# A change to a kernel

A Trainium2 kernel in raw Bass. Each change is traced through the code before it is run; then its result is given, and at the end why.

## The inputs

From the reference program:

~~~python
kernel_name = 'mk_adaln_d2_jaxref_r8_8c3f34'
~~~

The reference program's inputs, by name, type and shape:

~~~text
L0_attn_x: float32 [1, 2048, 128]
L0_attn_Wq: float32 [128, 128]
L0_attn_bq: float32 [128]
L0_attn_Wk: float32 [128, 128]
L0_attn_bk: float32 [128]
L0_attn_Wv: float32 [128, 128]
L0_attn_bv: float32 [128]
L0_ffn_cn_w1: float32 [128, 128]
L0_ffn_cn_b1: float32 [128]
L0_ffn_cn_w2: float32 [128, 64]
L0_ffn_cn_b2: float32 [64]
L0_ffn_cn_w3: float32 [64, 32]
L0_ffn_cn_b3: float32 [32]
L0_ffn_cn_w4: float32 [32, 1]
L0_ffn_cn_b4: float32 [1]
L0_ffn_gc_w1: float32 [128, 64]
L0_ffn_gc_b1: float32 [64]
L0_ffn_gc_w2: float32 [64, 32]
L0_ffn_gc_b2: float32 [32]
L0_ffn_gc_w3: float32 [32, 1]
L0_ffn_gc_b3: float32 [1]
L0_ffn_adaptive_range: float32 [1]
L0_c: float32 [1, 128]
L0_wmod: float32 [128, 768]
L1_attn_W_qkv: float32 [128, 384]
L1_attn_b_qkv: float32 [384]
L1_attn_W_proj: float32 [128, 128]
L1_attn_b_proj: float32 [128]
L1_ffn_w_router: float32 [8, 128]
L1_ffn_w_fc: float32 [8, 64, 128]
L1_ffn_w_proj: float32 [8, 128, 64]
L1_c: float32 [1, 128]
L1_wmod: float32 [128, 768]
~~~

## The kernel

This version passes the check below. Parts that the changes do not touch are left out, as marked.

~~~python
from contextlib import ExitStack
import concourse.bass as bass
from concourse import mybir
P = 128
C = 512
TPC = C // P
ALU = mybir.AluOpType
ACT = mybir.ActivationFunctionType
AX = mybir.AxisListType
F32 = mybir.dt.float32
BF16 = mybir.dt.bfloat16
LN_EPS = 1e-5
GATE_FLOOR = 0.25
MASKED = -1e30
CYCLES = 3
# ... lines 16 to 21 left out
def build(nc, x, Wq, bq, Wk, bk, Wv, bv, cn_w1, cn_b1, cn_w2, cn_b2, cn_w3, cn_b3, cn_w4, cn_b4,
          gc_w1, gc_b1, gc_w2, gc_b2, gc_w3, gc_b3, adaptive_range, c0, wmod0,
          W_qkv, b_qkv, W_proj, b_proj, w_router, w_fc, w_proj, c1, wmod1, out):
    _, S, D = x.shape
    T = S // P
    G = S // C
# ... lines 28 to 31 left out
    with ExitStack() as ctx:
        def sb(name, shape, dt=F32):
            return ctx.enter_context(nc.sbuf_tensor(name, shape, dt))
        def sem(name):
            return ctx.enter_context(nc.semaphore(name))
        xres = sb("xres", [P, T, D])
        ybuf = sb("ybuf", [P, 3, S])
        yT = ybuf[:, 0, :]
        yT_last = ybuf[:, 2, :]
        hT = ybuf[:, 1, :]
        kT = ybuf[:, 2, :]
# ... lines 43 to 135 left out
        mult = sb("mult", [P, S], BF16)
# ... lines 137 to 141 left out
        rsum1 = sb("rsum1", [P, 2])
        rinv1 = sb("rinv1", [P, TPC])
        attended = sb("attended", [P, TPC, D])
        vT = qT
        q1T = qT
        a1 = scores[:, 0, :].rearrange("p (r u t) -> p r u t", r=2, u=2)
        th = scores[:, 1, :].rearrange("p (r u t) -> p r u t", r=2, u=2)
        cpl = band[:, 0:2, :].rearrange("p b t -> p (b t)").bitcast(F32).rearrange("p (r u t) -> p r u t", r=2, u=2)
        gain = band[:, 2:4, :].rearrange("p b t -> p (b t)").bitcast(F32).rearrange("p (r u t) -> p r u t", r=2, u=2)
        loss = sign[:, 0, :, :].rearrange("p b t -> p (b t)").bitcast(F32).rearrange("p (r u t) -> p r u t", r=2, u=2)
        a2 = sb("a2", [P, 2, C])
        a3 = sb("a3", [2 * H3, 2, C])
        warm = sb("warm", [P, 1])
        lg = sb("lg", [P, T, EXPERTS])
        lgmax = sb("lgmax", [P, T])
        ranked = sb("ranked", [P, T, EXPERTS])
        best = sb("best", [P, T])
        onehot = sb("onehot", [P, T, EXPERTS], BF16)
        ohT = sb("ohT", [EXPERTS, S], BF16)
        relu_h = [scores[:, 0, i * C:(i + 1) * C] for i in range(3)]
        lrelu2 = [scores[:, 0, 3 * C:4 * C], scores[:, 1, 0:C]]
        picked = [scores[:, 1, i * C:(i + 1) * C] for i in range(1, 4)]
        probs0 = [probs[:, 0, :], probs[:, 1, :], scores[:, 0, :]]
        act2 = probs[:, :, :].rearrange("p b (c t) -> p b c t", c=TPC)
        sc4 = ctx.enter_context(nc.psum_tensor("sc4", [P, 4, C], F32))
        turn2 = ctx.enter_context(nc.psum_tensor("turn2", [P, 2, C], F32))
        b6 = ctx.enter_context(nc.psum_tensor("b6", [P, C], F32))
        b7 = ctx.enter_context(nc.psum_tensor("b7", [P, C], F32))
        bank = [sc4[:, i, :] for i in range(4)] + [turn2[:, i, :] for i in range(2)] + [b6[:, :], b7[:, :]]
        oh_ps = [bank[0].bitcast(BF16), bank[1].bitcast(BF16)]
        ld_x = [sem(f"ld_x{g}") for g in range(G)]
        ld_attn0 = sem("ld_attn0")
        ld_bias0 = sem("ld_bias0")
        ld_c = sem("ld_c")
        ld_wmod = [sem(f"ld_wmod{n}") for n in range(3)]
        ld_ffn0 = sem("ld_ffn0")
        ld_l1 = sem("ld_l1")
        ld_moe = sem("ld_moe")
        pool_chain = sem("pool_chain")
        ident_ready = sem("ident_ready")
        causal_ready = sem("causal_ready")
        consts_ready = sem("consts_ready")
        tanh_c_ready = sem("tanh_c_ready")
        silu_ready = sem("silu_ready")
        w0T_psum = sem("w0T_psum")
        w0T_ready = sem("w0T_ready")
        mod_psum = sem("mod_psum")
        mod_fetched = sem("mod_fetched")
        mod_ready = sem("mod_ready")
        w1T_psum = sem("w1T_psum")
        wv1T_ready = sem("wv1T_ready")
        wmoe_ready = sem("wmoe_ready")
        wvp_psum = sem("wvp_psum")
        wvp_ready = sem("wvp_ready")
        dve_chain = sem("dve_chain")
        ffn_w_ready = sem("ffn_w_ready")
        bias_row_ready = sem("bias_row_ready")
        stats_ready = sem("stats_ready")
        rstd_ready = sem("rstd_ready")
        norm_ready = sem("norm_ready")
        side_psum = sem("side_psum")
        side_ready = sem("side_ready")
        lnT_psum = sem("lnT_psum")
        lnT_ready = sem("lnT_ready")
        kv_psum = sem("kv_psum")
        kv_ready = sem("kv_ready")
        res_biased = sem("res_biased")
        score_psum = sem("score_psum")
        negmax_ready = sem("negmax_ready")
        exp_done = sem("exp_done")
        pT_psum = sem("pT_psum")
        pT_ready = sem("pT_ready")
        attn_psum = sem("attn_psum")
        attn_added = sem("attn_added")
        h1_psum = [sem(f"h1_psum{r}") for r in range(2)]
        h1_ready = [sem(f"h1_ready{r}") for r in range(2)]
        h2_psum = [sem(f"h2_psum{r}") for r in range(2)]
        h2_ready = [sem(f"h2_ready{r}") for r in range(2)]
        h3_psum = [sem(f"h3_psum{r}") for r in range(2)]
        h3_ready = [sem(f"h3_ready{r}") for r in range(2)]
# ... lines 222 to 227 stand in the diff
        gc_psum = sem("gc_psum")
        gc_ready = sem("gc_ready")
        cpl_ready = sem("cpl_ready")
        res_saved = sem("res_saved")
        gain_ready = sem("gain_ready")
        ffnT_psum = sem("ffnT_psum")
        q1_ready = sem("q1_ready")
        bn_done = sem("bn_done")
        s1_psum = sem("s1_psum")
        s1_ready = sem("s1_ready")
        signs_ready = sem("signs_ready")
        max1_ready = sem("max1_ready")
        bands_done = sem("bands_done")
        exp1_done = sem("exp1_done")
        p1T_psum = sem("p1T_psum")
        p1T_ready = sem("p1T_ready")
        attn1_psum = sem("attn1_psum")
        attn1_added = sem("attn1_added")
        lg_psum = sem("lg_psum")
        onehot_ready = sem("onehot_ready")
        ohT_psum = sem("ohT_psum")
        ohT_ready = sem("ohT_ready")
        fc_psum = sem("fc_psum")
        mask_psum = sem("mask_psum")
        relu_ready = sem("relu_ready")
        picked_ready = sem("picked_ready")
        act_ready = sem("act_ready")
        moe_psum = sem("moe_psum")
        out_ready = sem("out_ready")
        stored = sem("stored")
        def nchunks(i):
            return (i + TPC) // TPC
        def first_chunk(i):
            return sum(nchunks(j) for j in range(i))
        def width(i, c):
            return min(C, (i + 1) * P - c * C)
        SRING = 4
        REST = ((0, 3), (0, 4), (0, 5), (1, 0), (1, 1), (1, 3), (1, 4))
        KV_JOBS = (("k", 0, 2), ("v", 0, 3), ("q", 0, 0), ("k", 1, 1), ("v", 1, 2), ("k", 2, 3), ("k", 3, 4),
                   ("v", 2, 5), ("v", 3, 4), ("q", 1, 7), ("q", 2, 6), ("q", 3, 7))
        HALF = 2 * C
        HALVES = S // HALF
        TWIST_BANK = (6, 5, 7, 1)
        CONTEXT_BANK = 7
        FFN_OUT_BANK = (0, 1, 4, 5)
        LAST_LN_BANK = [bank[b] for b in (0, 2, 3, 7)]
        LOGIT_BANK = 1
        FC_BANK = (2, 3, 6)
        OUT_BANK = (4, 7)
        PICK_BANK = (0, 5)
        ONEHOT_PARTS = ((0, 8), (8, 12), (12, 16))
        def onehot_psum(h):
            a, b = ONEHOT_PARTS[h]
            at = (0, 2 * P, 2 * P)[h]
            return oh_ps[min(h, 1)][0:EXPERTS, at:at + (b - a) * P]
        QKV_JOBS = 4 * G
        def chunk_of(r, u):
            return 2 * (1 - r) + u
        def tiles_ahead(i):
            if i + 2 < 2 * TPC:
                return [i + 2]
            return [i + 1] if 2 * TPC <= i + 1 < T else []
        SIDE_STEPS = QKV_JOBS + G - 1 - 5
        def side_bank(j):
            return bank[4 + j] if j < 4 else bank[4]
        x_t = x.rearrange("a (t p) d -> p (a t) d", p=P)
        out_t = out.rearrange("a (t p) d -> p (a t) d", p=P)
        def col(w):
            return w.rearrange("(p a) -> p a", a=1)
        block = ctx.enter_context(nc.Block())
        @block.sync
        def _(sp):
            sp.dma_start(xres[:, 0:TPC, :], x_t[:, 0:TPC, :]).then_inc(ld_x[0], 16)
            sp.dma_start(wmod[:, 0, 0:3 * P], wmod0[:, 0:3 * P]).then_inc(ld_wmod[0], 16)
            for n, w in enumerate((Wq, Wk, Wv)):
                sp.dma_start(wqkv0_raw[:, n, :], w).then_inc(ld_attn0, 16)
            for g in range(1, G):
                sp.dma_start(xres[:, g * TPC:(g + 1) * TPC, :],
                             x_t[:, g * TPC:(g + 1) * TPC, :]).then_inc(ld_x[g], 16)
                if g == 1:
                    sp.dma_start(wmod[:, 0, 3 * P:6 * P], wmod0[:, 3 * P:6 * P]).then_inc(ld_wmod[1], 16)
                    sp.dma_start(wmod[:, 1, :], wmod1).then_inc(ld_wmod[2], 16)
            sp.dma_start(wqkv1[:, :, :], W_qkv.rearrange("d (n e) -> d n e", n=3)).then_inc(ld_l1, 16)
            sp.dma_start(wproj1[:, :], W_proj).then_inc(ld_l1, 16)
            sp.dma_start(bproj_row[:, :], b_proj.partition_broadcast(P)).then_inc(ld_l1, 16)
            for n in range(3):
                sp.dma_start(bqkv1[:, n:n + 1], col(b_qkv[n * P:(n + 1) * P])).then_inc(ld_l1, 16)
            sp.dma_start(wr_raw[:, :], w_router).then_inc(ld_moe, 16)
            for c in range(TPC):
                sp.dma_start(wfc_raw[:, c, :],
                             w_fc[2 * c:2 * c + 2, :, :].rearrange("u h d -> (u h) d")).then_inc(ld_moe, 16)
            sp.dma_start(wpr_raw[:, :, :], w_proj.rearrange("e d h -> d e h")).then_inc(ld_moe, 16)
            for dst, src in ((w1s[:, :], cn_w1), (w2s[:, :], cn_w2), (g1s[:, :], gc_w1), (g2s[:, :], gc_w2),
                             (g3s[:, :], gc_w3), (w4s[0:H3, :], cn_w4), (w4s[H3:2 * H3, :], cn_w4),
                             (cb1[:, :], col(cn_b1)), (cb2[0:H2, :], col(cn_b2)), (cb2[H2:P, :], col(cn_b2)),
                             (cb3[0:H3, :], col(cn_b3)), (cb3[H3:2 * H3, :], col(cn_b3)),
                             (cb4[:, :], cn_b4.partition_broadcast(P)), (gb1s[:, :], col(gc_b1)),
                             (gb2s[:, :], col(gc_b2)), (gb3s[:, :], gc_b3.partition_broadcast(P)),
                             (arange[:, :], adaptive_range.partition_broadcast(P))):
                sp.dma_start(dst, src).then_inc(ld_ffn0, 16)
            sp.wait_ge(consts_ready, 1)
            for u in range(2):
                sp.dma_start(w3s[u * H2:(u + 1) * H2, u * H3:(u + 1) * H3], cn_w3).then_inc(ld_ffn0, 16)
            for g in range(G):
                sp.wait_ge(out_ready, g + 1)
                sp.dma_start(out_t[:, g * TPC:(g + 1) * TPC, :],
                             xres[:, g * TPC:(g + 1) * TPC, :]).then_inc(stored, 16)
            sp.wait_ge(stored, 16 * G)
        FFN_LOADS = 19
        @block.gpsimd
        def _(pool):
            pool.memset(ident[:, :], 0.0)
            pool.memset(ones[:, :], 1.0)
            pool.memset(edge_bias[:, 0:1], -BAND_EDGES[2])
            pool.memset(edge_bias[:, 1:2], -BAND_EDGES[3])
            pool.memset(epsilon[:, :], LN_EPS)
            pool.memset(minus_unit[:, :], -BAND_UNIT * SCALE1)
            pool.memset(neghalf[:, :], -0.5).then_inc(pool_chain, 1)
            pool.wait_ge(pool_chain, 1)
            pool.affine_select(out=ident[:, :], in_=ident[:, :], compare_op=ALU.not_equal, fill=1.0,
                               base=0, pattern=[[-1, P]], channel_multiplier=1).then_inc(ident_ready, 1)
            pool.memset(causal[:, :], 0.0)
            pool.memset(identb[:, :], 0.0).then_inc(pool_chain, 1)
            pool.wait_ge(pool_chain, 2)
            pool.affine_select(out=identb[:, :], in_=identb[:, :], compare_op=ALU.not_equal, fill=1.0,
                               base=0, pattern=[[-1, P]], channel_multiplier=1)
            pool.affine_select(out=causal[:, :], in_=causal[:, :], compare_op=ALU.is_ge, fill=MASKED,
                               base=0, pattern=[[-1, P]], channel_multiplier=1).then_inc(causal_ready, 1)
            def ln_rstd(ph, g):
                n = ph * G + g
# ... lines 358 to 364 stand in the diff
            pool.memset(w3s[:, :], 0.0)
            pool.memset(twist[:, :], 0.0)
            for e in range(EXPERTS):
                pool.memset(tie_rank[:, :, e:e + 1], float(EXPERTS - e))
            pool.memset(expert_sel[:, :, :, :], 0.0).then_inc(pool_chain, 1)
            pool.wait_ge(pool_chain, 3 + G)
            for j0, src, sgn in ((0, 64, 1.0), (32, 96, -1.0), (64, 0, -1.0), (96, 32, 1.0)):
                pool.affine_select(out=twist[:, j0:j0 + 32], in_=twist[:, j0:j0 + 32],
                                   compare_op=ALU.not_equal, fill=sgn, base=-src,
                                   pattern=[[-1, 32]], channel_multiplier=1)
            pool.affine_select(out=expert_sel[:, :, :, :], in_=expert_sel[:, :, :, :],
                               compare_op=ALU.not_equal, fill=1.0, base=0,
                               pattern=[[-2, TPC], [-1, 2], [0, 64]],
                               channel_multiplier=1).then_inc(consts_ready, 1)
            pool.wait_ge(bias_row_ready, 1)
            for g in range(G):
                pool.wait_ge(norm_ready, g + 1)
                pool.tensor_tensor(xres[:, g * TPC:(g + 1) * TPC, :], xres[:, g * TPC:(g + 1) * TPC, :],
                                   add0_row[:, :].unsqueeze(1).to_broadcast([P, TPC, P]),
# ... lines 384 to 389 stand in the diff
                pool.tensor_copy(qbuf[:, u, :], q1T[:, bass.ds(j * P, P)]).then_inc(q1_ready, 1)
            def next_query(j, u):
                pool.wait_ge(s1_psum, (j - 1) * HALVES)
                place_query(j, u)
            def last_rstd(g):
# ... lines 395 to 401 stand in the diff
            place_query(0, 0)
            place_query(1, 1)
            pool.wait_ge(wvp_ready, 1)
            for g in range(G):
                pool.wait_ge(norm_ready, 2 * G + g + 1)
                pool.tensor_tensor(xres[:, g * TPC:(g + 1) * TPC, :], xres[:, g * TPC:(g + 1) * TPC, :],
                                   add1_row[:, :].unsqueeze(1).to_broadcast([P, TPC, P]),
                                   ALU.add).then_inc(res_biased, 1)
            def negate_max(j, u):
                pool.wait_ge(max1_ready, j + 1)
                pool.tensor_tensor(negmax1[:, u:u + 1], max1[:, u:u + 1], minus_unit[:, :], ALU.mult)\
                  .then_inc(bands_done, 1)
            next_query(2, 0)
            negate_max(0, 0)
            next_query(3, 1)
            negate_max(1, 1)
            pool.wait_ge(kv_ready, len(KV_JOBS))
            next_query(4, 0)
            negate_max(2, 0)
            with pool.Fori(0, G - 2) as g:
                for t in range(TPC):
                    next_query(g * TPC + (t + 5), (t + 1) % 2)
                    if t == TPC - 1:
                        last_rstd(g)
                    negate_max(g * TPC + (t + 3), (t + 1) % 2)
            for j in range(T - 5, T):
                if j + 2 < T:
                    next_query(j + 2, j % 2)
                if j == T - 2:
                    last_rstd(G - 2)
                negate_max(j, j % 2)
            last_rstd(G - 1)
        @block.scalar
        def _(act):
            act.dma_start(c_col[:, 0:1], c0.rearrange("a p -> p a")).then_inc(ld_c, 16)
            act.dma_start(c_col[:, 1:2], c1.rearrange("a p -> p a")).then_inc(ld_c, 16)
            act.dma_start(bqk0[:, 0:1], col(bq)).then_inc(ld_bias0, 16)
            act.dma_start(bqk0[:, 1:2], col(bk)).then_inc(ld_bias0, 16)
            act.dma_start(bv_row[:, :], bv.partition_broadcast(P)).then_inc(ld_bias0, 16)
            act.wait_ge(ident_ready, 1)
            nc.scalar.activation(warm[:, :], ones[:, 0:1], ACT.Tanh)
            act.wait_ge(ld_c, 32)
            nc.scalar.activation(tanh_c[:, :], c_col[:, :], ACT.Tanh, scale=0.5).then_inc(tanh_c_ready, 1)
            act.wait_ge(w0T_psum, 1)
            nc.scalar.activation(wqkvT0[:, 0:2, :], bank[0].rearrange("p (n e) -> p n e", n=4)[:, 0:2, :],
                                 ACT.Copy).then_inc(w0T_ready, 1)
            def affine(dst, g, src, layer, shift, scale):
                return nc.scalar.activation(dst[:, g * C:(g + 1) * C], src, ACT.Identity,
                                            bias=modc[:, layer, shift:shift + 1],
                                            scale=modp[:, layer, scale:scale + 1])
            def fetch_side(j):
                act.wait_ge(side_psum, j + 1)
                g, what, src = j // 4, j % 4, side_bank(j)
                if j >= QKV_JOBS:
                    ins = affine(yT, j - QKV_JOBS, src, 0, 3, 4)
                elif what == 0:
                    ins = affine(hT, g, src, 0, 0, 1)
                elif what == 3:
                    ins = nc.scalar.activation(v[:, g * TPC:(g + 1) * TPC, :],
                                               src.rearrange("p (t e) -> p t e", t=TPC), ACT.Copy)
                elif what == 1:
                    ins = nc.scalar.activation(qT[:, g * C:(g + 1) * C], src, ACT.Identity,
                                               bias=bq0_scaled[:, :], scale=SCALE0)
                else:
                    ins = nc.scalar.activation(kT[:, g * C:(g + 1) * C], src, ACT.Identity, bias=bqk0[:, 1:2])
                ins.then_inc(side_ready, 1)
            act.wait_ge(mod_ready, 1)
            for j in range(4):
                fetch_side(j)
            def exp_tile(i):
                act.wait_ge(negmax_ready, i + 1)
                if i >= 3:
                    act.wait_ge(attn_psum, i - 2)
                for c in range(nchunks(i)):
                    w = width(i, c)
                    nc.scalar.activation(probs0[i % 3][:, c * C:c * C + w],
                                         bank[(first_chunk(i) + c) % SRING][:, 0:w], ACT.Exp,
                                         bias=negmax[:, i:i + 1],
                                         accum_out=rs[:, i, c:c + 1]).then_inc(exp_done, 1)
            exp_tile(0)
# ... lines 482 to 493 left out
            def fetch_twisted(k):
                act.wait_ge(tw_psum, k + 1)
                nc.scalar.activation(vT[:, k * C:(k + 1) * C], bank[TWIST_BANK[k]], ACT.Copy).then_inc(tw_ready, 1)
# ... lines 497 to 537 left out
            with act.Fori(0, CYCLES - 1) as cyc:
# ... lines 539 to 543 left out
            cycle_act(CYCLES - 1)
            for u in range(2):
                act.wait_ge(th_ready[0], 2 * (CYCLES - 1) + (u + 1))
# ... lines 547 to 564 left out
            def fetch_kv(n):
                what, g, b = KV_JOBS[n]
                act.wait_ge(kv_psum, n + 1)
                if what == "v":
                    ins = nc.scalar.activation(v[:, g * TPC:(g + 1) * TPC, :],
                                               bank[b].rearrange("p (t e) -> p t e", t=TPC), ACT.Copy)
                else:
                    ins = nc.scalar.activation((q1T if what == "q" else kT)[:, g * C:(g + 1) * C], bank[b],
                                               ACT.Identity, bias=bqkv1[:, "qk".index(what):"qk".index(what) + 1])
                ins.then_inc(kv_ready, 1)
# ... lines 575 to 596 left out
            def attend_act(j, u, scores_too=True, meanwhile=((), ()), exp=True):
# ... lines 598 to 602 left out
                for h in range(HALVES):
# ... lines 604 to 607 left out
                    if scores_too:
                        act.wait_ge(s1_ready, j * HALVES + 3 * HALVES)
                        ins = sign_part(u, h, 0, S)
                    for step, n in meanwhile[h]:
                        step(n)
                if scores_too:
                    ins.then_inc(signs_ready, 1)
# ... lines 615 to 623 left out
            with act.Fori(1, T // 2 - 2) as pair:
# ... lines 625 to 661 left out
        def _(dve):
            links = [0]
            def link(ins):
                links[0] += 1
                ins.then_inc(dve_chain, 1)
                dve.wait_ge(dve_chain, links[0])
# ... lines 668 to 682 left out
            def ln_norm(n, g):
# ... lines 684 to 686 left out
                for t in range(TPC):
                    k = n * TPC + t
                    last = nc.vector.tensor_scalar(nrm[:, n % G, t, :], xres[:, g * TPC + t, :],
                                                   mv[:, k, 0:1], rstd[:, k:k + 1], ALU.subtract, ALU.mult)
# ... lines 691 to 696 left out
            link(nc.vector.scalar_tensor_tensor(out=silu_col[:, :], in0=tanh_c[:, :], scalar=1.0,
                                                in1=c_col[:, :], op0=ALU.add, op1=ALU.mult))
            for n in range(2):
                last = nc.vector.tensor_scalar(silu_b[:, n, :], ones[:, :], silu_col[:, n:n + 1], 0.5,
                                               ALU.mult, ALU.mult)
            last.then_inc(silu_ready, 1)
            def gate(out, sgn, mag, src, done=None):
                link(nc.vector.tensor_scalar(sgn, src, 0.0, 2.0, ALU.is_ge, ALU.mult))
                link(nc.vector.scalar_tensor_tensor(out=mag, in0=sgn, scalar=-1.0, in1=src,
                                                    op0=ALU.add, op1=ALU.mult))
                link(nc.vector.tensor_scalar(mag, mag, GATE_FLOOR, None, ALU.max))
                last = nc.vector.scalar_tensor_tensor(out=out, in0=sgn, scalar=-1.0, in1=mag,
                                                      op0=ALU.add, op1=ALU.mult)
# ... lines 710 to 714 left out
            nc.vector.tensor_scalar(bq0_scaled[:, :], bqk0[:, 0:1], SCALE0, None, ALU.mult)
# ... lines 716 to 721 left out
            nc.vector.tensor_tensor(wqkvT0[:, 2, :], wvT0_raw[:, :], gate_row[:, 0, :], ALU.mult)\
# ... lines 723 to 726 left out
            nc.vector.tensor_tensor(add0_row[:, :], bv_row[:, :], gate_row[:, 0, :], ALU.mult)\
# ... lines 728 to 730 left out
            def other_modulation():
# ... lines 732 to 737 left out
                nc.vector.tensor_scalar(gb0_diag[:, :], ident[:, :], gb0_col[:, :], None, ALU.mult)
# ... lines 739 to 741 left out
            def net_weights():
                dve.wait_ge(ld_ffn0, 16 * FFN_LOADS)
                nc.vector.tensor_scalar(w4b[:, :], ones[0:2 * H3, :], w4s[:, :], None, ALU.mult)
                nc.vector.tensor_scalar(g3b[:, :], ones[0:H3, :], g3s[:, :], None, ALU.mult)
                nc.vector.tensor_scalar(cb4h[:, :], cb4[:, :], 0.5, None, ALU.mult)
                nc.vector.tensor_scalar(gb3h[:, :], gb3s[:, :], 0.5, None, ALU.mult)
                nc.vector.tensor_scalar(cpl_b[:, :], arange[:, :], 0.3, None, ALU.mult)
                dve.wait_ge(ld_l1, 96)
                nc.vector.tensor_scalar(bv1_b[:, :], ones[:, :], bqkv1[:, 2:3], None, ALU.mult)\
                  .then_inc(ffn_w_ready, 1)
            def later_weights():
                nc.vector.tensor_copy(wfcT[:, :, :], bank[0].rearrange("p (c e) -> p c e", c=TPC))
                nc.vector.tensor_tensor(wpr[:, :, :], bank[1].rearrange("p (c e) -> p c e", c=TPC),
                                        gate_row[:, 2, :].unsqueeze(1).to_broadcast([P, TPC, P]), ALU.mult)\
                  .then_inc(wmoe_ready, 1)
            def row_max(i):
                n = nchunks(i)
                for c in range(n):
                    q = first_chunk(i) + c
                    dve.wait_ge(score_psum, q + 1)
                    last = nc.vector.tensor_reduce((negmax[:, i:i + 1] if n == 1 else mx[:, i, c:c + 1]),
                                                   bank[q % SRING][:, 0:width(i, c)], AX.X, ALU.max, negate=(n == 1))
                if n > 1:
                    link(last)
                    last = nc.vector.tensor_reduce(negmax[:, i:i + 1], mx[:, i, 0:n], AX.X, ALU.max, negate=True)
                last.then_inc(negmax_ready, 1)
            def fetch_pT(i, c):
                q = first_chunk(i) + c
                n = width(i, c) // P
                dve.wait_ge(pT_psum, q + 1)
                nc.vector.tensor_copy(pT[:, q % 2, 0:n, :],
                                      bank[5 + q % 2][:, 0:n * P].rearrange("p (t q) -> p t q", t=n))\
                  .then_inc(pT_ready, 1)
            def context_part(k):
                dve.wait_ge(side_ready, QKV_JOBS + k + 1)
                nc.vector.reduce_sum(ctx_parts[:, k:k + 1], yT[:, k * C:(k + 1) * C], AX.X)\
                  .then_inc(y_ready[1 - k // 2], 1)
            row_max(0)
            row_max(1)
            for i in range(T):
                n = nchunks(i)
                for c in range(min(2, n)):
                    fetch_pT(i, c)
                for j in tiles_ahead(i):
                    row_max(j)
                for c in range(2, n):
                    fetch_pT(i, c)
                if i == 1:
                    other_modulation()
                if i == 2:
                    other_gates()
                if i == 3:
                    net_weights()
                if i == T - 3:
                    context_part(0)
                    context_part(1)
                if i == T - 2:
                    context_part(2)
                if i == T - 1:
                    dve.wait_ge(w1T_psum, 1)
                    nc.vector.tensor_copy(wvT1[:, :], bank[2][:, 0:P])
                    nc.vector.tensor_copy(wrT[:, :], bank[2][:, P:P + EXPERTS]).then_inc(wv1T_ready, 1)
                if i >= TPC and i % TPC == 0:
                    ln_norm(G + i // TPC - 1, i // TPC - 1)
                dve.wait_ge(exp_done, first_chunk(i + 1))
                if n > 1:
                    link(nc.vector.reduce_sum(rsum[:, i:i + 1], rs[:, i, 0:n], AX.X))
                link(nc.vector.reciprocal(rinv[:, i:i + 1], rsum[:, i:i + 1] if n > 1 else rs[:, i, 0:1]))
                dve.wait_ge(attn_psum, i + 1)
                dve.wait_ge(res_biased, i // TPC + 1)
                nc.vector.scalar_tensor_tensor(out=xres[:, i, :], in0=bank[7][:, 0:P], scalar=rinv[:, i:i + 1],
                                               in1=xres[:, i, :], op0=ALU.mult, op1=ALU.add).then_inc(attn_added, 1)
                if i % TPC == TPC - 1:
                    dve.wait_ge(attn_added, i + 1)
                    ln_stats(G + i // TPC, i // TPC)
            later_weights()
            ln_norm(2 * G - 1, G - 1)
            context_part(G - 1)
            for r in range(2):
                dve.wait_ge(y_ready[r], 2)
            link(nc.vector.reduce_sum(ctx_sum[:, :], ctx_parts[:, :], AX.X))
            nc.vector.tensor_scalar(ctx_mean[:, :], ctx_sum[:, :], 1.0 / S, None, ALU.mult).then_inc(ctx_ready, 1)
            dve.wait_ge(wvp_psum, 1)
            nc.vector.tensor_tensor(wvp1[:, :], bank[4][:, 0:P], gate_row[:, 1, :], ALU.mult)
            link(nc.vector.tensor_tensor(add1_pre[:, :], bank[4][:, P:2 * P], bproj_row[:, :], ALU.add))
            nc.vector.tensor_tensor(add1_row[:, :], add1_pre[:, :], gate_row[:, 1, :], ALU.mult)\
              .then_inc(wvp_ready, 1)
            dve.wait_ge(gc_ready, 3)
            link(nc.vector.tensor_scalar(cpl_a0[:, :], g_th[:, :], 0.7, None, ALU.mult))
            link(nc.vector.tensor_scalar(cpl_a1[:, :], cpl_a0[:, :], arange[:, :], None, ALU.mult))
            link(nc.vector.tensor_scalar(cpl_a[:, :], cpl_a1[:, :], 0.1, None, ALU.add))
            base = links[0]
            dve.wait_ge(tw_ready, G)
            def coupling(r, u, cyc):
                dve.wait_ge(th_ready[r], cyc * 2 + (u + 1))
# ... lines 837 to 851 stand in the diff
                for u in range(2):
                    ins = nc.vector.tensor_tensor(loss[:, r, u, :], cpl[:, r, u, :], state(cyc, chunk_of(r, u)),
                                                  ALU.mult)
                ins.then_inc(dve_chain, 1)
                dve.wait_ge(dve_chain, at)
                for u in range(2):
                    k = chunk_of(r, u)
# ... lines 859 to 870 stand in the diff
                    coupling(r, u, CYCLES - 1)
                    links[0] += 1
# ... lines 873 to 878 stand in the diff
                dve.wait_ge(ffnT_psum, g + 1)
                ln_stats(2 * G + g, g, bank[FFN_OUT_BANK[g]].rearrange("p (t e) -> p t e", t=TPC))
            def residual_norm(g):
                dve.wait_ge(res_saved, g + 1)
                ln_norm(2 * G + g, g)
            last_gain(0)
            last_gain(1)
            residual_stats(0)
            for g in range(1, G):
                if g + 1 < G:
                    last_gain(g + 1)
                residual_stats(g)
                residual_norm(g - 1)
            residual_norm(G - 1)
            BLINKS = 4
            def lower_bands(u, a, b):
                for k in range(2):
                    last = nc.vector.tensor_scalar(band[:, k, a:b], scores[:, u, a:b], BAND_EDGES[k] / SCALE1,
                                                   BAND_STEPS[k], ALU.is_ge, ALU.mult)
                return last
            def upper_steps(u, a, b):
                for k in range(2):
                    nc.vector.tensor_scalar(sign[:, u, k, a:b], scores[:, u, a:b], BAND_EDGES[2 + k] / SCALE1,
                                            2 * BAND_STEPS[2], ALU.is_ge, ALU.mult)
            def bands(j, slot, at, i=None, t=None, g=None):
                u = slot % 2
                s = scores[:, u, :]
                first = type(j) is int and j == 0
                if first:
                    for h in range(HALVES):
                        dve.wait_ge(s1_ready, h + 1)
                        upper_steps(u, h * HALF, (h + 1) * HALF)
                        last = lower_bands(u, h * HALF, (h + 1) * HALF)
                    last.then_inc(dve_chain, 1)
                else:
                    dve.wait_ge(s1_ready, j * HALVES + HALVES)
                    lower_bands(u, 0, S).then_inc(dve_chain, 1)
                if t == 0:
                    dve.wait_ge(res_biased, g + 2 * G)
                    dve.wait_ge(norm_ready, g + 3 * G)
                if i is not None:
                    add_attention(i, t)
                dve.wait_ge(dve_chain, at + 1)
                nc.vector.tensor_tensor(band_sum[:, 0, :], band[:, 0, :], band[:, 1, :], ALU.add)
                if i is not None:
                    dve.wait_ge(attn1_added, i + 1)
                    nc.vector.bn_stats(st[:, 3 * T + t, :], attended[:, t, :]).then_inc(bn_done, 1)
                if not first:
                    dve.wait_ge(signs_ready, j)
                nc.vector.tensor_tensor(band[:, 2, :], sign[:, u, 0, :], sign[:, u, 1, :], ALU.add)\
                  .then_inc(dve_chain, 1)
                dve.wait_ge(dve_chain, at + 2)
                if i is not None:
                    dve.wait_ge(bn_done, i + 1)
                step, start = (1.0, BAND_BASE - 2 * BAND_STEPS[2]) if first else (BAND_STEPS[2], BAND_BASE)
                nc.vector.tensor_scalar(band_sum[:, 1, :], band[:, 2, :], step, start,
                                        ALU.mult, ALU.add).then_inc(dve_chain, 1)
                if i is not None:
                    last = nc.vector.bn_aggr(mv[:, 3 * T + t, :], st[:, 3 * T + t, :])
                    if t == TPC - 1:
                        last.then_inc(stats_ready, 1)
                dve.wait_ge(dve_chain, at + 3)
                nc.vector.tensor_tensor(mult[:, :], band_sum[:, 0, :], band_sum[:, 1, :], ALU.add)\
                  .then_inc(dve_chain, 1)
                dve.wait_ge(dve_chain, at + 4)
                if not first:
                    dve.wait_ge(exp1_done, j)
                    before = (slot + TPC - 1) % TPC
                    nc.vector.reciprocal(rinv1[:, before:before + 1], rsum1[:, 1 - u:2 - u])
                nc.vector.tensor_tensor_reduce(out=probs[:, u, :], in0=mult[:, :], in1=s, scale=1.0,
                                               scalar=-3.0e38, op0=ALU.mult, op1=ALU.max,
                                               accum_out=max1[:, u:u + 1]).then_inc(max1_ready, 1)
            def add_attention(i, t):
                dve.wait_ge(attn1_psum, i + 1)
                nc.vector.scalar_tensor_tensor(out=attended[:, t, :], in0=bank[6 + t % 2][:, 0:P],
                                               scalar=rinv1[:, t:t + 1],
                                               in1=xres[:, bass.ds(i, 1), :].rearrange("p a d -> p (a d)"),
                                               op0=ALU.mult, op1=ALU.add).then_inc(attn1_added, 1)
            def last_norm(g):
                dve.wait_ge(rstd_ready, g + (3 * G + 1))
                for t in range(TPC):
                    k = 3 * T + t
                    last = nc.vector.tensor_scalar(nrm[:, bass.ds(g, 1), t, :].rearrange("p a d -> p (a d)"),
                                                   attended[:, t, :], mv[:, k, 0:1], rstd[:, k:k + 1],
                                                   ALU.subtract, ALU.mult)
                last.then_inc(norm_ready, 1)
            base = links[0]
            bands(0, 0, base)
            bands(1, 1, base + BLINKS)
            bands(2, 2, base + 2 * BLINKS)
            dve.wait_ge(res_biased, 2 * G)
            dve.wait_ge(lnT_psum, G)
            with dve.Fori(0, G - 1) as g:
                for t in range(TPC):
                    bands(g * TPC + (t + 3), (t + 3) % TPC, g * (TPC * BLINKS) + (base + BLINKS * (t + 3)),
                          g * TPC + t, t, g)
                last_norm(g)
            bands(T - 1, TPC - 1, base + BLINKS * (T - 1), T - TPC, 0, G - 1)
            links[0] = base + BLINKS * T
# ... lines 978 to 980 left out
            def choose(part, a, b):
# ... lines 982 to 988 left out
                link(nc.vector.tensor_tensor(ranked[:, a:b, :], ranked[:, a:b, :], tie_rank[:, a:b, :], ALU.mult))
# ... lines 990 to 993 left out
            def pick_rows(n):
# ... lines 995 to 997 left out
                nc.vector.tensor_tensor(picked[n % 3], lrelu2[n % 2], bank[PICK_BANK[n % 2]], ALU.mult)\
# ... lines 999 to 1040 left out
        def _(pe):
# ... lines 1042 to 1062 left out
            def side_job(j):
# ... lines 1064 to 1070 left out
                elif what == 3:
                    for t in range(TPC):
                        last = mm(dst[:, t * P:(t + 1) * P], hT[:, g * C + t * P:g * C + (t + 1) * P],
                                  wqkvT0[:, 2, :], start=True, stop=True)
                else:
                    last = mm(dst, wqkvT0[:, what - 1, :], hT[:, g * C:(g + 1) * C], start=True, stop=True)
# ... lines 1077 to 1091 left out
            def score_chunks(i):
                for c in range(nchunks(i)):
# ... lines 1094 to 1098 left out
                    last = mm(bank[q % SRING][:, 0:w], qT[:, i * P:(i + 1) * P], kT[:, c * C:c * C + w],
# ... lines 1100 to 1103 left out
            def transpose_probs(i, c):
# ... lines 1105 to 1108 left out
                for b in range(width(i, c) // P):
                    last = tr(bank[5 + q % 2][:, b * P:(b + 1) * P],
                              probs0[i % 3][:, c * C + b * P:c * C + (b + 1) * P], ident[:, :])
# ... lines 1112 to 1155 left out
            def layer1(r, u, cyc):
                k = chunk_of(r, u)
                pe.wait_ge(y_ready[r], cyc * 2 + (u + 1))
                mm(bank[2 * r + u], w1s[:, :],
                   ybuf[:, bass.ds(cyc, 1), k * C:(k + 1) * C].rearrange("p a t -> p (a t)"),
                   start=True, stop=True).then_inc(h1_psum[r], 1)
            def twisted(k):
                mm(bank[TWIST_BANK[k]], twist[:, :], yT[:, k * C:(k + 1) * C], start=True, stop=True)\
# ... lines 1164 to 1203 left out
            with pe.Fori(0, CYCLES - 1) as cyc:
# ... lines 1205 to 1213 left out
            def output_state(g):
                for t in range(TPC):
                    dst = bank[FFN_OUT_BANK[g]][:, t * P:(t + 1) * P]
                    mm(dst, ident[:, :], xres[:, g * TPC + t, :], start=(t == 0), stop=False)
                    mm(dst, yT_last[:, g * C + t * P:g * C + (t + 1) * P], gb0_diag[:, :], start=False, stop=False)
            def output_gain(g):
                r, u = 1 - g // 2, g % 2
                pe.wait_ge(gain_ready, g + 1)
                for t in range(TPC):
                    last = mm(bank[FFN_OUT_BANK[g]][:, t * P:(t + 1) * P], gain[:, r, u, t * P:(t + 1) * P],
                              gb0_diag[:, :], start=False, stop=(t == TPC - 1))
                last.then_inc(ffnT_psum, 1)
            layer3(1, CYCLES - 1)
            layer2(0, CYCLES - 1)
            layer4(1, CYCLES - 1)
            layer3(0, CYCLES - 1)
            output_state(0)
            layer4(0, CYCLES - 1)
# ... lines 1232 to 1237 left out
            def features(dst, g, n):
                return mm(dst, wqkv1[:, n, :], hT[:, g * C:(g + 1) * C], start=True, stop=True)
            def kv_job(n):
# ... lines 1241 to 1245 left out
                if what == "v":
                    for t in range(TPC):
                        last = mm(bank[b][:, t * P:(t + 1) * P], hT[:, g * C + t * P:g * C + (t + 1) * P],
# ... lines 1249 to 1256 left out
            def early_scores(h, n):
                pe.wait_ge(kv_ready, n)
                for c in range(2 * h, 2 * h + 2):
                    last = mm(bank[c], qbuf[:, 0, :], kT[:, c * C:(c + 1) * C], start=True, stop=True)
                last.then_inc(s1_psum, 1)
            pe.wait_ge(th_ready[0], 2 * CYCLES)
            pe.wait_ge(th_ready[1], 2 * CYCLES)
# ... lines 1264 to 1279 left out
            def score_tile(j, u):
                pe.wait_ge(q1_ready, j + 1)
                for h in range(HALVES):
                    pe.wait_ge(s1_ready, (j - 1) * HALVES + (h + 1))
                    for c in range(2 * h, 2 * h + 2):
                        last = mm(bank[c], qbuf[:, u, :], kT[:, c * C:(c + 1) * C], start=True, stop=True)
# ... lines 1286 to 1320 left out
            with pe.Fori(1, T // 2 - 2) as pair:
# ... lines 1322 to 1331 left out
            def expand(n):
# ... lines 1333 to 1335 left out
                mm(bank[FC_BANK[n % 3]], wfcT[:, c, :], hT[:, g * C:(g + 1) * C], start=True, stop=True).then_inc(fc_psum, 1)
            def pick(n):
# ... lines 1338 to 1340 left out
                mm(bank[PICK_BANK[n % 2]], expert_sel[:, c, :, :].rearrange("p u h -> p (u h)"),
                   ohT[:, g * C:(g + 1) * C], start=True, stop=True).then_inc(mask_psum, 1)
# ... lines 1343 to 1420 left out
~~~

## The check

Each version is built for the chip and then run in the instruction-level simulator with its race detector on. The run must end, and the outputs must be finite and agree with the reference within bounds. A version can fail by a data race, a semaphore race, a deadlock, NaN or inf, wrong values, a read of memory that it has not written, or a refusal by the build. The simulator fills memory that was never written with NaN and refuses most reads of bytes that still belong to an earlier tile.

## Change 1, to the kernel above

~~~diff
--- before.py
+++ after.py
@@ -222,6 +222,8 @@
         z_psum = [sem(f"z_psum{r}") for r in range(2)]
         th_ready = [sem(f"th_ready{r}") for r in range(2)]
         y_ready = [sem(f"y_ready{r}") for r in range(2)]
+        coupled0 = sem("coupled0")
+        turned0 = sem("turned0")
         tw_psum = sem("tw_psum")
         tw_ready = sem("tw_ready")
         ctx_ready = sem("ctx_ready")
@@ -358,7 +360,7 @@
                 s = slice(n * TPC, (n + 1) * TPC)
                 pool.wait_ge(stats_ready, n + 1)
                 pool.tensor_scalar(veps[:, s], mv[:, s, 1], LN_EPS, None, ALU.add).then_inc(pool_chain, 1)
-                pool.wait_ge(pool_chain, n + (3 if ph == 0 else 4))
+                pool.wait_ge(pool_chain, n + (3, 4, 4 + CYCLES - 1)[ph])
                 pool.tensor_tensor(rstd[:, s], veps[:, s], neghalf[:, :], ALU.pow).then_inc(rstd_ready, 1)
             for g in range(G):
                 ln_rstd(0, g)
@@ -384,6 +386,17 @@
                                    ALU.add).then_inc(res_biased, 1)
             for g in range(G):
                 ln_rstd(1, g)
+            for cyc in range(CYCLES - 1):
+                pool.wait_ge(coupled0, 2 * cyc + 2)
+                for u in range(2):
+                    kc = chunk_of(0, u)
+                    ins = pool.tensor_tensor(loss[:, 0, u, :], cpl[:, 0, u, :], ybuf[:, cyc, kc * C:(kc + 1) * C], ALU.mult)
+                ins.then_inc(pool_chain, 1)
+                pool.wait_ge(pool_chain, 2 * G + 4 + cyc)
+                for u in range(2):
+                    vs = vT[:, chunk_of(0, u) * C:(chunk_of(0, u) + 1) * C]
+                    ins = pool.tensor_tensor(vs, vs, loss[:, 0, u, :], ALU.subtract)
+                ins.then_inc(turned0, 1)
             for g in range(G):
                 ln_rstd(2, g)
             def place_query(j, u):
@@ -395,7 +408,7 @@
                 s = slice(3 * T, 3 * T + TPC)
                 pool.wait_ge(stats_ready, g + (3 * G + 1))
                 pool.tensor_tensor(veps[:, s], mv[:, s, 1], epsilon[:, :], ALU.add).then_inc(pool_chain, 1)
-                pool.wait_ge(pool_chain, g + (3 * G + 4))
+                pool.wait_ge(pool_chain, g + (3 * G + 4 + CYCLES - 1))
                 pool.tensor_tensor(rstd[:, s], veps[:, s], neghalf[:, :], ALU.pow).then_inc(rstd_ready, 1)
                 pool.tensor_copy(xres[:, bass.ds(g * TPC, TPC), :], attended[:, :, :]).then_inc(res_biased, 1)
             pool.wait_ge(kv_ready, 3)
@@ -837,15 +850,21 @@
                 nc.vector.tensor_scalar(cpl[:, r, u, :], th[:, r, u, :], cpl_b[:, :], cpl_a[:, :],
                                         ALU.mult, ALU.add).then_inc(dve_chain, 1)
             def state(i, k):
-                return ybuf[:, bass.ds(i, 1), k * C:(k + 1) * C].rearrange("p a t -> p (a t)")
+                return ybuf[:, i, k * C:(k + 1) * C]
             def couple(r, cyc, at):
                 for u in range(2):
                     k = chunk_of(r, u)
+                    if r == 0 and cyc > 0:
+                        dve.wait_ge(turned0, cyc)
                     coupling(r, u, cyc)
-                    dve.wait_ge(dve_chain, at + (2 * u + 1))
-                    nc.vector.tensor_tensor(gain[:, r, u, :], cpl[:, r, u, :], vT[:, k * C:(k + 1) * C], ALU.mult)\
-                      .then_inc(dve_chain, 1)
-                    dve.wait_ge(dve_chain, at + (2 * u + 2))
+                    dve.wait_ge(dve_chain, at + ((2 * u + 1) if r == 1 else (u + 1)))
+                    ins = nc.vector.tensor_tensor(gain[:, r, u, :], cpl[:, r, u, :], vT[:, k * C:(k + 1) * C], ALU.mult)
+                    if r == 1:
+                        ins.then_inc(dve_chain, 1)
+                        dve.wait_ge(dve_chain, at + (2 * u + 2))
+                    else:
+                        ins.then_inc(coupled0, 1)
+                        dve.wait_ge(coupled0, 2 * cyc + u + 1)
                     nc.vector.tensor_tensor(state(cyc + 1, k), state(cyc, k), gain[:, r, u, :], ALU.add)\
                       .then_inc(y_ready[r], 1)
             def lose(r, cyc, at):
@@ -859,12 +878,11 @@
                     vs = vT[:, k * C:(k + 1) * C]
                     ins = nc.vector.tensor_tensor(vs, vs, loss[:, r, u, :], ALU.subtract)
                 ins.then_inc(dve_chain, 1)
-            with dve.Fori(0, CYCLES - 1) as cyc:
-                couple(1, cyc, cyc * 12 + base)
-                couple(0, cyc, cyc * 12 + (base + 4))
-                lose(1, cyc, cyc * 12 + (base + 9))
-                lose(0, cyc, cyc * 12 + (base + 11))
-            links[0] = base + 12 * (CYCLES - 1)
+            for cyc in range(CYCLES - 1):
+                couple(1, cyc, cyc * 8 + base)
+                couple(0, cyc, cyc * 8 + (base + 4))
+                lose(1, cyc, cyc * 8 + (base + 7))
+            links[0] = base + 8 * (CYCLES - 1)
             def last_gain(g):
                 r, u = 1 - g // 2, g % 2
                 if g < 2:
@@ -873,6 +891,7 @@
                     dve.wait_ge(dve_chain, links[0])
                 else:
                     dve.wait_ge(cpl_ready, g - 1)
+                    dve.wait_ge(turned0, CYCLES - 1)
                 nc.vector.tensor_tensor(gain[:, r, u, :], (cpl if g < 2 else th)[:, r, u, :],
                                         vT[:, g * C:(g + 1) * C], ALU.mult).then_inc(gain_ready, 1)
             def residual_stats(g):
~~~

### Trace

1. Hunks in order.
 - Two semaphores, `coupled0` and `turned0`.
 - `ln_rstd`: the `pool_chain` wait adds 3, 4 or 4+CYCLES-1 by phase.
 - Pool gains a block of two trips. It reads `cpl[:,0]`, `ybuf[:,cyc]` and `vT` chunks 2 and 3, writes `loss[:,0]` and `vT` chunks 2 and 3, and increments `pool_chain` and `turned0`.
 - `last_rstd`: the `pool_chain` wait moves up by CYCLES-1.
 - `state`: plain index instead of `bass.ds`. `couple`: for r=0 a `turned0` wait is added, and the gain increments `coupled0` instead of `dve_chain`.
 - The DVE `Fori` becomes a Python loop with stride 8; `lose(0, ...)` is removed.
 - `last_gain`: for g>=2 a wait for `turned0` at CYCLES-1.

2. `pool_chain` by hand, G=4. The printed increments use `C`-sized groups, and `FFN_OUT_BANK` with four entries agrees with G=4, so S=2048 and T=16. Memsets give 1 and 2. `ln_rstd(0,g)` has n=0..3, reaches 3..6 and waits n+3 = 3..6. `expert_sel` gives 7 = 3+G. `ln_rstd(1,g)` has n=4..7, reaches 8..11 and waits n+4 = 8..11. The new block reaches 12 and 13; its wait is `2 * G + 4 + cyc` = 12 and 13. `ln_rstd(2,g)` has n=8..11, reaches 14..17 and waits n+6 = 14..17. `last_rstd(g)` reaches 18..21 and waits g+3G+6 = 18..21. Every count is exact, and only Pool increments this semaphore.

3. `dve_chain` by hand. In trip 0, `couple(1)` with at=base makes coupling +1, gain +2, coupling +3, gain +4, and waits at+1..at+4. `couple(0)` with at=base+4 increments only at its two couplings, to +5 and +6; its waits are at+u+1 = +5 and +6. `lose(1)` with at=base+7 makes +7, waits +7, and its subtract makes +8. The stride of 8 fits. Trip 1 runs +9..+16, and `links[0] = base + 16`. The next coupling in `last_gain` makes +17 while `links[0] += 1` gives +17. `BLINKS` counting starts later from `links[0]`, so it follows.

4. Does the first wait of trip 1 still cover the last subtract of trip 0? `couple(1, 1, base+8)` waits base+9 before its gain reads `vT` chunk 0. The subtract carried increment 8, from an earlier DVE instruction. The Trainium skill's PSUM page calls the VectorE queue strict FIFO, and the count cannot be 9 unless 8 has arrived. The u=0 subtract, without an increment, precedes that one on the same queue. Closed.

5. `coupled0`. Trip 0: gains make 1 and 2, DVE waits `2 * cyc + u + 1` = 1 and 2, Pool waits 2. Trip 1: 3 and 4, DVE waits 3 and 4, Pool waits 4. There is a single incrementer. `turned0` goes to 1 and 2 from Pool only; waits are 1 (trip 1) and 2 (`last_gain`, g=2 and 3). No other increment can meet these waits.

6. Can the two engines block each other? Pool trip 0 needs `coupled0`>=2, which DVE issues before any `turned0` wait because of `cyc > 0`. DVE trip 1 needs `turned0`>=1 from Pool trip 0. Pool trip 1 needs 4, issued after that. Pool reaches the block after `ln_rstd(1,3)`, which needs `stats_ready`>=8, signalled at i=T-1 in DVE's attention loop, ahead of the coupling loop. `ln_rstd(2,0)` needs statistics from `residual_stats(0)`, which comes after the loops and needs Pool only for work already placed earlier. `wvp_ready` is waited after the block. No cycle.

7. Are Pool's reads ordered after their writers? The gain for u waits for `cpl[:,0,u]` through `dve_chain`, and its completion raises `coupled0`; at 2cyc+2 both halves of `cpl[:,0]` are written. `vT` was written by ACT under `tw_ready`, and DVE executes `dve.wait_ge(tw_ready, G)` first. `ybuf[:,0]` chunks 2 and 3 came from ACT's `affine(yT, ...)`; DVE's `context_part` waits `side_ready` for them. Pool inherits these orders.

8. Trip 1 reads `ybuf[:,1]` chunks 2 and 3, written by DVE's state add in trip 0 with an increment of `y_ready[0]`, not of `coupled0`. Is this a race? `y_ready[0]` has 2 from the contexts, then 3 and 4 from trip 0. PE `layer1` at cyc=1 waits `cyc * 2 + (u + 1)` = 3 and 4. DVE's `coupling(0,u,1)` waits `th_ready[0]` at 3 and 4; its producing lines are partly left out, but it carries the network's result on that layer input. Also, the adds precede the trip-1 gains on DVE's FIFO queue, with `dve_chain` waits between them. Closed.

9. Writes against readers. Pool subtracts into `vT` chunks 2 and 3 only after both trip gains have read them, because `coupled0` is raised by those gains. DVE's next read is behind `dve.wait_ge(turned0, cyc)`. DVE's next write of `cpl[:,0,u]` is `coupling(0,u,1)`, placed after that same wait; Pool's product read `cpl` before its subtract could start. In trip 2, `last_gain(0)` and `(1)` couple only r=1, and g>=2 reads `th`, not `cpl`. The `turned0` wait at 2 stands before the gain that reads `vT[:, g * C:...]` for g=2 and 3.

10. Pool to Pool. The skill's GPSIMD page warns that consecutive Pool instructions are no barrier between cores, though each core keeps its own partitions. Here all operands start at the same partitions, and a `pool_chain` wait separates product from subtract. Only the u=1 product carries the increment; a core processes its share of u=0 first. Trip 1's overwrite of `loss[:,0]` follows `coupled0`>=4, hence `turned0`>=1, hence the trip-0 subtract. Closed.

11. Overlap of `loss` halves: `sign[:,0]` is 2×2048 bf16, or 2048 fp32 = 2×2×512. Pool uses r=0 (the first 1024), DVE r=1. `vT` chunks 0 and 1 stay with DVE, 2 and 3 with Pool. Disjoint.

12. Later reuse. `hT` is `ybuf[:,1]`: layer 1's chunk 2 needs its norm, hence `residual_stats(2)`, hence `ffnT_psum`>=3 and PE's `gain_ready`>=3, raised after DVE waited `turned0`>=2. Chunk 3 likewise. `q1T` chunks 2 and 3 overlay `vT`, and their q jobs consume those `hT` chunks. `q1T` chunks 0 and 1 are not Pool's. `sign[:,0]` and `band[:,0]`, which Pool reads as `cpl[:,0]`, are next written in `bands(0)`, on DVE after the same wait. The other users' printed writes fall later; lines 547 to 564 are left out, and `last_gain` takes only `th` from them.

13. Values: the product uses the old state `ybuf[:, cyc]` and the current `cpl`, then `vT -= loss`, the same formula as `lose(0)`. The last trip's state in `ybuf[:,2]` does not touch Pool's input. The number of updates stays two.

14. Legality: Pool's operands are SBUF fp32 views; none is in PSUM, and `mult` and `subtract` are elementwise. `state` gets Python integers from the unrolled loop. `chunk_of` and the views are defined outside the blocks. Two more semaphores on the printed list stay below the 256 on the core, of which some are reserved.

15. Weighing: all counts match, and no open ordering was found. The riskiest new access is Pool's write of `vT` chunks 2 and 3 beside DVE, closed by `pool.wait_ge(coupled0, 2 * cyc + 2)` before and by the two `dve.wait_ge(turned0, ...)` lines after. The remaining doubt is in left-out ACT lines. The forecast is that this version passes.

Verdict before the run: it passes the check (chance of passing: 91 in 100).

### Result

The version passed the check. It also gave the right result on a Trainium2 chip.

## Why change 1 passed

A near version deadlocked:

~~~text
DeadlockException: Deadlock detected!
simulate(): machine quiescent with 18 timeline(s) still parked — deadlock:
  core 0 I-1404: parked on SemWait { wait: SyncWait { sync_type: semaphore, id: 168, ant_name: Some("turned0"), wait_mode: sem_ge_imm, wait_value: Some(1), wait_reg: None }, receive_overhead_ns: 11 }
  core 0 I-197: parked on SemWait { wait: SyncWait { sync_type: semaphore, id: 113, ant_name: Some("pool_chain"), wait_mode: sem_ge_imm, wait_value: Some(13), wait_reg: None }, receive_overhead_ns: 35 }
[cut]
~~~

From that version to this one:

~~~diff
--- before.py
+++ after.py
@@ -393,5 +393,5 @@
                     ins = pool.tensor_tensor(loss[:, 0, u, :], cpl[:, 0, u, :], ybuf[:, cyc, kc * C:(kc + 1) * C], ALU.mult)
                 ins.then_inc(pool_chain, 1)
-                pool.wait_ge(pool_chain, 3 + 2 * G + 1 + cyc + 1)
+                pool.wait_ge(pool_chain, 2 * G + 4 + cyc)
                 for u in range(2):
                     vs = vT[:, chunk_of(0, u) * C:(chunk_of(0, u) + 1) * C]
~~~

The easiest break is the count on `pool_chain` inside the new Pool block. With G=4 the two memset steps bring it to 2, `ln_rstd(0, g)` to 6, the `expert_sel` memset to 7 and `ln_rstd(1, g)` to 11. The first product of the block makes 12, the second 13. `pool.wait_ge(pool_chain, 2 * G + 4 + cyc)` asks for exactly 12 and 13.

The near version had `3 + 2 * G + 1 + cyc + 1`, which is 13 in the first trip. Pool alone increments this semaphore, and its next increment stands behind the wait. The message shows this: I-197 is parked on `pool_chain` at 13, and another instruction on `turned0` at 1. The latter is likely `dve.wait_ge(turned0, cyc)` in trip 1, since Pool's subtract never raised `turned0`.

The rule comes from the code: a wait may ask for no more than the increments that can happen without it. The later waits were shifted by the same two increments: `(3, 4, 4 + CYCLES - 1)[ph]` gives 14 to 17 and `3 * G + 4 + CYCLES - 1` gives 18 to 21, each equal to what has been raised. The data side is held by `coupled0` before Pool's writes and `turned0` after them.

The trace in hindsight. The forecast was right. Step 2 decided it: it recounted `pool_chain` and found the block's waits at 12 and 13, the values its own products raise. Step 6 showed that `coupled0` and `turned0` close no cycle, and steps 8, 9 and 12 closed the shared buffers. Step 8 rested partly on left-out lines that produce `th_ready`, step 11 took the dtype and shape of `sign` from its view, and step 12 left lines 547 to 564 unseen. The simulator pass settles its doubts about deadlock and races there; the chip run shows a right result, not the absence of every race.

To carry over. When work that increments a chained semaphore is inserted on an engine, recount that chain from its first increment, and check that the new wait equals the count just raised and that every later wait moved by the number of added increments.
